# A change to a kernel

A Trainium2 kernel in raw Bass. Each change is traced through the code before it is run; then its result is given, and at the end why.

## The inputs

From the reference program:

~~~python
kernel_name = 'mk_conv_preact_d4_conv_nhwc192_1e7ddb'
~~~

The reference program's inputs, by name, type and shape:

~~~text
x: float32 [4, 64, 64, 192]
L0_conv_in_proj_weight: float32 [768, 192]
L0_conv_out_proj_weight: float32 [192, 384]
L0_conv_x_proj_weight: float32 [4, 44, 384]
L0_conv_dt_projs_weight: float32 [4, 384, 12]
L0_conv_dt_projs_bias: float32 [4, 384]
L0_conv_A_logs: float32 [1536, 16]
L0_conv_Ds: float32 [1536]
L0_conv_out_norm_weight: float32 [384]
L0_conv_out_norm_bias: float32 [384]
L1_conv_in_proj_w: float32 [768, 192]
L1_conv_conv_w: float32 [384, 1, 3, 3]
L1_conv_conv_b: float32 [384]
L1_conv_x_proj_w: float32 [4, 44, 384]
L1_conv_dt_w: float32 [4, 384, 12]
L1_conv_dt_bias: float32 [4, 384]
L1_conv_A_logs: float32 [1536, 16]
L1_conv_Ds: float32 [1536]
L1_conv_ln_w: float32 [384]
L1_conv_ln_b: float32 [384]
L1_conv_out_proj_w: float32 [192, 384]
L2_conv_in_proj_w: float32 [768, 192]
L2_conv_conv_w: float32 [384, 1, 3, 3]
L2_conv_conv_b: float32 [384]
L2_conv_x_proj_weight: float32 [4, 128, 384]
L2_conv_dt_projs_weight: float32 [4, 384, 96]
L2_conv_dt_projs_bias: float32 [4, 384]
L2_conv_A_logs: float32 [1536, 16]
L2_conv_Ds: float32 [1536]
L2_conv_ln_gamma: float32 [384]
L2_conv_ln_beta: float32 [384]
L2_conv_out_proj_w: float32 [192, 384]
L3_conv_in_proj_w: float32 [768, 192]
L3_conv_conv_w: float32 [3, 3, 1, 384]
L3_conv_conv_b: float32 [384]
L3_conv_x_proj_weight: float32 [4, 44, 384]
L3_conv_dt_projs_weight: float32 [4, 384, 12]
L3_conv_dt_projs_bias: float32 [4, 384]
L3_conv_A_logs: float32 [1536, 16]
L3_conv_Ds: float32 [1536]
L3_conv_ln_gamma: float32 [384]
L3_conv_ln_beta: float32 [384]
L3_conv_out_proj_w: float32 [192, 384]
~~~

## The kernel

This version passes the check below. Parts that the changes do not touch are left out, as marked.

~~~python
import numpy as np
import concourse.bass as bass
from concourse import mybir
from contextlib import ExitStack
F32 = mybir.dt.float32
ALU = mybir.AluOpType
ACT = mybir.ActivationFunctionType
AX = mybir.AxisListType
P = 128
IMAGES, H, W = 4, 64, 64
L = H * W
DM, DI, NS, K = 192, 384, 16, 4
GROUPS = 32
CB = 96
NCB = DM // CB
NDB = DI // P
T = 512
NCH = L // T
RW = T // W
SG = 4
NG = NS // SG
ITEMS = NG * NDB
RING = 4
TP = T + 2
PW = W + 2
TAPS = 9
PE_TAPS = 4
GN_EPS = 1e-5
LN_EPS = (1e-6, 1e-6, 1e-5, 1e-5)
RANK = (12, 12, 96)
MAX_LOG = 83.0
LN_SLACK = 2.0 ** -23
V_DTB = 0
V_D = V_DTB + K * NDB
V_ALOG = V_D + K * NDB
V_LNW = V_ALOG + K * NDB * NS
V_LNB = V_LNW + NDB
V_CB = V_LNB + NDB
V_TAP = V_CB + NDB
V_ALL = V_TAP + NDB * TAPS
def wait(eng, sem, value):
    if not (isinstance(value, int) and value <= 0):
        eng.wait_ge(sem, value)
def build(nc, x_in, ident_in, group_in, ones_in, w_in, w_out, w_xp, w_dt, vecs, out):
    ctx = ExitStack()
    with ctx:
        def sb(name, shape):
            return ctx.enter_context(nc.sbuf_tensor(name, shape, F32))
# ... lines 49 to 67 left out
        skip_w = pad[:, :, L:L + P]
        regA = sb("regA", [P, 2 * 2 * SG * T + RING * SG * TP])
        regB = sb("regB", [P, 2 * 2 * NDB * T + T + 2 * 2 * T + 2 * SG * TP])
        xT = regA[0:CB, 0:NCB * L].rearrange("p (c t) -> p c t", c=NCB)
        spare = regA[:, NCB * L:2 * NCB * L]
        bc = regA[:, 0:4 * SG * T].rearrange("p (q b n t) -> p q b n t", q=2, b=2, n=SG)
        ring = regA[:, 4 * SG * T:].rearrange("p (r n t) -> p r n t", r=RING, n=SG)
        runs = slice(1, 1 + T)
        o = 0
        dt = regB[:, o:o + 2 * NDB * T].rearrange("p (q d t) -> p q d t", q=2, d=NDB); o += 2 * NDB * T
# ... lines 78 to 95 left out
        ps = ctx.enter_context(nc.psum_tensor("ps", [P, 8, T], F32))
        xd_dram = [nc.dram_tensor(f"xd_{l}", (K, NCH, RANK[l] + 2 * NS, T), F32).ap() for l in range(3)]
        x_dram = nc.dram_tensor("x_keep", (CB, NCB, L), F32).ap()
        sems = [ctx.enter_context(nc.semaphore(f"s{i}")) for i in range(32)]
        all_sems = range(sems[0].num, sems[-1].num + 1)
        assert [s.num for s in sems] == list(all_sems)
        def image_of(ap, b):
            return ap[bass.ds(b, 1)].rearrange("o p c t -> (o p) c t")
        def chunk_stats(c, sem):
            for cb in range(NCB):
                nc.vector.bn_stats(x_stats[:, cb, bass.ds(c, 1), :].rearrange("p o s -> p (o s)"),
                                   xT[:, cb, bass.ds(c * T, T)]).then_inc(sem, 1)
        def in_order(view, k, d, n):
            at = n if k < 2 else n * -1 + (NCH - 1)
            v = view[:, d, :]
            if k % 2 == 0:
                return v[:, bass.ds(at * T, T)]
            return v.rearrange("p (h w) -> p w h", w=W)[:, bass.ds(at * RW, RW), :]
        def as_chunk(tile, k):
            return tile if k % 2 == 0 else tile.rearrange("p (w h) -> p w h", h=H)
        with nc.Block(no_gpsimd_drain=True) as block:
            loaded, = sems[:1]
            @block.sync
            def _(sp):
                sp.dma_start(ident[:], ident_in).then_inc(loaded, 16)
                sp.dma_start(group_mean[:], group_in).then_inc(loaded, 16)
                sp.dma_start(chan_mean[:], ones_in).then_inc(loaded, 16)
                sp.wait_ge(loaded, 48)
            @block.vector
            def _(dve):
                nc.vector.memset(gn_eps[:], GN_EPS)
        nc.all_engine_barrier(sems_to_clear=all_sems)
        def norm_conv(l, b):
# ... lines 129 to 133 left out
            XN_FREE, PAD_FREE = 2, 2
            CV_FREE = 2 * NDB
            DT_TAPS = TAPS - PE_TAPS
            STEP_FREE = CV_FREE * DT_TAPS
            with nc.Block(no_gpsimd_drain=True) as block:
                @block.sync
                def _(sp):
                    if l == 0:
                        for h, loaded in enumerate((x_half0, x_half1)):
                            at = slice(h * L // 2, (h + 1) * L // 2)
                            sp.dma_start(xT[:, :, at], image_of(x_in, b)[:, :, at]).then_inc(loaded, 16)
                    sp.dma_start(in_w, w_in[l]).then_inc(in_loaded, 16)
                    sp.dma_start(vec[:], vecs[l]).then_inc(w_ready, 16)
                    sp.dma_start(out_w, w_out[l]).then_inc(w_ready, 16)
                    if not last:
                        M = RANK[l] + 2 * NS
                        sp.dma_start(xp_w[:, :, :, 0:M], w_xp[l][:, 0:2]).then_inc(w_ready, 16)
                        sp.dma_start(dt_w[0:RANK[l]], w_dt[l][:, 0:2]).then_inc(w_ready, 16)
                    if l in (1, 2):
                        sp.dma_start(x_dram, xT).then_inc(x_saved, 16)
                        sp.wait_ge(x_saved, 16)
                    if l == 0:
                        sp.wait_ge(x_half0, 16)
                        sp.wait_ge(x_half1, 16)
                    sp.wait_ge(in_loaded, 16)
                    sp.wait_ge(w_ready, weights)
                @block.gpsimd
                def _(pool):
                    if conv:
                        v = pad[:].rearrange("p d (h w) -> p d h w", w=PW)
                        nc.gpsimd.memset(v[:, :, 0, :], 0.0).then_inc(border, 1)
                        nc.gpsimd.memset(v[:, :, PW - 1, :], 0.0).then_inc(border, 1)
                        nc.gpsimd.memset(v[:, :, 1:PW - 1, 0], 0.0).then_inc(border, 1)
                        nc.gpsimd.memset(v[:, :, 1:PW - 1, PW - 1], 0.0).then_inc(border, 1)
                @block.vector
                def _(dve):
                    dve.sem_inc(pad_made, PAD_FREE)
# ... lines 171 to 178 left out
                    for cb in range(NCB):
                        nc.vector.bn_aggr(gn_chan[:, cb, :],
                                          x_stats[:, cb].rearrange("p n s -> p (n s)")
                                          ).then_inc(sum_made, 1)
                    dve.wait_ge(sum_mm, 1)
                    nc.vector.tensor_scalar(gn_mean[:], ps[0:CB, 6, 0:NCB], -1.0, None,
                                            ALU.mult).then_inc(mean_made, 1)
                    dve.wait_ge(mean_made, 1)
                    nc.vector.tensor_tensor(gn_dev[:], gn_chan[:, :, 0], gn_mean[:],
                                            ALU.add).then_inc(mean_made, 1)
                    dve.wait_ge(mean_made, 2)
                    for cb in range(NCB):
                        nc.vector.scalar_tensor_tensor(
                            gn_sum[:, cb:cb + 1], gn_dev[:, cb:cb + 1], gn_dev[:, cb:cb + 1],
                            gn_chan[:, cb, 1:2], ALU.mult, ALU.add).then_inc(sq_made, 1)
                    dve.wait_ge(rstd_made, 1)
                    nc.vector.tensor_tensor(gn_bias[:], gn_mean[:], gn_rstd[:],
                                            ALU.mult).then_inc(bias_made, 1)
                    dve.wait_ge(w_ready, weights)
                    nc.vector.memset(ln_eps[:], LN_EPS[l]).then_inc(dve_own, 1)
                    dv = vec[:, V_D:V_D + K * NDB].rearrange("p (k d) -> p d k", k=K)
                    nc.vector.tensor_reduce(dsum[:], dv, AX.X, ALU.add).then_inc(dve_own, 1)
                    if last:
                        dve.wait_ge(dve_own, 2)
                        nc.vector.tensor_scalar(dsum[:], dsum[:], 1.0 / K, None, ALU.mult)
                    else:
                        al = vec[:, V_ALOG:V_ALOG + K * NDB * NS]
                        av = a_neg[:].rearrange("p k d n -> p (k d n)")
                        nc.vector.tensor_scalar(av, al, MAX_LOG, None, ALU.min).then_inc(dve_own, 1)
                    v = pad[:].rearrange("p d (h w) -> p d h w", w=PW)
                    if conv:
                        dve.wait_ge(border, 4)
                    with dve.Fori(0, NCH // 2) as j:
                        for q in range(2):
# ... lines 213 to 218 left out
                            else:
                                dst = u[:, :, bass.ds(c * T, T)]
                            nc.vector.tensor_copy(dst, src).then_inc(pad_made, 1)
                    if not last:
                        dve.wait_ge(a_made, 1)
                        nc.vector.tensor_scalar(av, av, -1.0, None, ALU.mult)
                    if not conv:
                        return
                    dve.wait_ge(pad_made, PAD_FREE + NCH)
                    with dve.Fori(0, NCH // 2) as j:
                        for q in range(2):
                            c = j * 2 + q
                            for s in range(DT_TAPS):
                                tap = PE_TAPS + s
                                for d in range(NDB):
# ... lines 234 to 241 left out
                                    else:
                                        dve.wait_ge(cv_step, STEP_FREE + c * NDB * DT_TAPS
                                                    + NDB * (s - 1) + d + 1)
                                        part = dst
                                    nc.vector.scalar_tensor_tensor(
                                        dst, src, wt, part, ALU.mult, ALU.add).then_inc(cv_step, 1)
                @block.scalar
                def _(act):
                    if conv:
                        act.sem_inc(cv_used, CV_FREE)
                    nc.scalar.preload_act_table_set("natural_log_exp_and_others")
                    act.wait_ge(var_mm, 1)
                    nc.scalar.activation(gn_rstd[:], ps[0:CB, 6, 0:NCB], ACT.Ln,
                                         bias=gn_eps[:]).then_inc(act_own, 1)
                    act.wait_ge(act_own, 1)
                    nc.scalar.activation(gn_rstd[:], gn_rstd[:], ACT.Exp,
                                         scale=-0.5).then_inc(rstd_made, 1)
                    act.wait_ge(bias_made, 1)
                    with act.Fori(0, NCH // 2) as j:
                        for q in range(2):
                            c = j * 2 + q
                            act.wait_ge(in_mm, c + 1)
                            for cb in range(NCB):
                                nc.scalar.activation(xn[:, q, cb, :], xT[:, cb, bass.ds(c * T, T)],
                                                     ACT.Identity, bias=gn_bias[:, cb:cb + 1],
                                                     scale=gn_rstd[:, cb:cb + 1]).then_inc(xn_made, 1)
                    if not last:
                        act.wait_ge(dve_own, 3)
                        av = a_neg[:].rearrange("p k d n -> p (k d n)")
                        nc.scalar.activation(av, av, ACT.Exp).then_inc(a_made, 1)
                    if not conv:
                        return
                    nc.scalar.preload_act_table_set("silu_and_others")
                    act.wait_ge(w_ready, weights)
                    for tap in range(PE_TAPS):
                        for d in range(NDB):
                            j = V_TAP + d * TAPS + tap
                            nc.scalar.activation(tap_w[:, tap, d, :], ident[:], ACT.Copy,
                                                 scale=vec[:, j:j + 1]).then_inc(tap_made, 1)
                    with act.Fori(0, NCH // 2) as j:
                        for q in range(2):
                            c = j * 2 + q
                            for d in range(NDB):
                                act.wait_ge(cv_step, STEP_FREE + c * NDB * DT_TAPS
                                            + NDB * (DT_TAPS - 1) + d + 1)
                                nc.scalar.activation(u[:, d, bass.ds(c * T, T)], cv[:, q, d, :],
                                                     ACT.Silu, bias=vec[:, V_CB + d:V_CB + d + 1]
                                                     ).then_inc(cv_used, 1)
                @block.tensor
                def _(pe):
                    pe.sem_inc(in_mm, XN_FREE)
                    pe.wait_ge(sum_made, NCB)
                    nc.tensor.matmul(ps[0:CB, 6, 0:NCB], group_mean[:], gn_chan[:, :, 0],
                                     start=True, stop=True).then_inc(sum_mm, 1)
                    pe.wait_ge(mean_made, 1)
                    pe.wait_ge(sq_made, NCB)
                    nc.tensor.matmul(ps[0:CB, 6, 0:NCB], group_mean[:], gn_sum[:],
                                     start=True, stop=True).then_inc(var_mm, 1)
                    pe.wait_ge(in_loaded, 16)
                    with pe.Fori(0, NCH // 2) as j:
                        for q in range(2):
                            c = j * 2 + q
                            pe.wait_ge(xn_made, c * NCB + NCB)
                            pe.wait_ge(pad_made, c + 1)
                            for d in range(NDB):
                                for cb in range(NCB):
                                    last_mm = nc.tensor.matmul(
                                        ps[:, 3 * q + d, :], in_w[:, cb, d * P:(d + 1) * P],
                                        xn[:, q, cb, :], start=cb == 0, stop=cb == NCB - 1)
                            last_mm.then_inc(in_mm, 1)
                    if not conv:
                        return
                    v = pad[:].rearrange("p d (h w) -> p d h w", w=PW)
                    pe.wait_ge(tap_made, PE_TAPS * NDB)
                    pe.wait_ge(border, 4)
                    pe.wait_ge(pad_made, PAD_FREE + NCH)
                    with pe.Fori(0, NCH // 2) as j:
                        for q in range(2):
                            c = j * 2 + q
                            for d in range(NDB):
                                pe.wait_ge(cv_step, c * NDB * DT_TAPS + d + 1)
                                for tap in range(PE_TAPS):
                                    last_mm = nc.tensor.matmul(
                                        ps[:, 3 * q + d, :].rearrange("p (r w) -> p r w", w=W),
                                        tap_w[:, tap, d, :],
                                        v[:, d, bass.ds(c * RW + tap // 3, RW), tap % 3:tap % 3 + W],
                                        start=tap == 0, stop=tap == PE_TAPS - 1)
                                last_mm.then_inc(cv_mm, 1)
            nc.all_engine_barrier(sems_to_clear=all_sems)
        def scan(l):
            R = RANK[l]
            M = R + 2 * NS
            (bc_q0, bc_q1, dts_loaded, padded, xd_mm, xd_copied, xd_pre, xd_stored, z_mm, z_read,
             sp_abs, sp_exp, sp_ready, sp_half, dt_made, dtu_made, b_made, a_made, scanned,
             carried, g_made, y_mm, y_kept, xw_loaded, dw_loaded) = sems[:25]
            bc_loaded = (bc_q0, bc_q1)
            Y_BANK, X_BANK = 4, 7
            PADS = 4
            PRE_FREE = 2
            COPIED = PRE_FREE + NCH
            PE_Z = 0
            ACT_SP = (3, 5, 7)
            DVE_SP = (5, 7, 9)
            POOL_SP = (None, 8, 10)
            PE_XD, ACT_XD = 5, 10
            PE_Y = 3 * NDB
            ACT_Y = (2, 3, 4)
            def chunk(k, n, half):
                return k, n, half, k * NCH + n
            def chunks(eng, step):
                for k in range(K):
                    before = chunk(k - 1, NCH - 1, NCH // 2 - 1) if k else None
                    after = chunk(k + 1, 0, 0) if k + 1 < K else None
                    step(chunk(k, 0, 0), before, chunk(k, 1, 0), 0)
                    with eng.Fori(0, NCH // 2 - 1) as j:
                        c = [chunk(k, j * 2 + i, j + i // 2) for i in range(4)]
                        step(c[1], c[0], c[2], 1)
                        step(c[2], c[1], c[3], 0)
                    step(chunk(k, NCH - 1, NCH // 2 - 1), chunk(k, NCH - 2, NCH // 2 - 1), after, 1)
            def xd_of(k, n):
                return xd_dram[l][k][bass.ds(n, 1)].rearrange("o m t -> (o m) t")
            def make_dtu(eng, c, d, par):
                k, n, _, S = c
                eng.wait_ge(dt_made, S * NDB + d + 1)
                eng.tensor_tensor(as_chunk(dtu[:, par, d, :], k), as_chunk(dt[:, par, d, :], k),
                                  in_order(u, k, d, n), ALU.mult).then_inc(dtu_made, 1)
            with nc.Block(no_gpsimd_drain=True) as block:
                @block.sync
                def _(sp):
                    def load_dts(c):
                        k, n, _, S = c
                        wait(sp, z_mm, NDB * S)
                        sp.dma_start(dts[0:R], xd_of(k, n)[0:R]).then_inc(dts_loaded, 16)
                    sp.sem_inc(xd_pre, 16 * PRE_FREE)
                    for n in range(NCH):
                        sp.wait_ge(xd_copied, PRE_FREE + n + 1)
                        sp.wait_ge(xd_pre, (PRE_FREE + n) * 16)
                        sp.dma_start(xd_of(0, n), xd_sb2[0:M, n % 2, :]).then_inc(xd_pre, 16)
                    sp.wait_ge(xd_pre, (PRE_FREE + NCH) * 16)
                    load_dts(chunk(0, 0, 0))
                    def step(this, before, after, par):
                        k, n, _, S = this
                        if isinstance(n, int) and n == 0 and 0 < k < K - 1:
                            sp.wait_ge(xd_mm, k * NCH + NCH)
                            sp.dma_start(xp_w[:, (k + 1) % 2, :, 0:M], w_xp[l][:, k + 1]
                                         ).then_inc(xw_loaded, 16)
                            sp.wait_ge(z_mm, NDB * k * NCH)
                            sp.dma_start(dt_w[0:R, (k + 1) % 2], w_dt[l][:, k + 1]
                                         ).then_inc(dw_loaded, 16)
                        if after:
                            if after[0]:
                                sp.wait_ge(xd_stored, (after[3] - NCH + 1) * 16)
                            load_dts(after)
                        for g in range(NG):
                            wait(sp, b_made, (S * NG + g - 1) * NDB)
                            wait(sp, g_made, (S * NG + g - 1) * NDB)
                            src = xd_of(k, n)[R:M].rearrange("(b g n) t -> g b n t", b=2, g=NG)[g]
                            for b in range(2):
                                sp.dma_start(bc[:, g % 2, b], src[b].partition_broadcast(P)
                                             ).then_inc(bc_loaded[g % 2], 16)
                    chunks(sp, step)
                @block.tensor
                def _(pe):
                    def project_x(k, n, bank):
                        if k > 1:
                            pe.wait_ge(xw_loaded, (k - 1) * 16)
                        for d in range(NDB):
                            mm = nc.tensor.matmul(as_chunk(ps[0:M, bank, :], k),
                                                  xp_w[:, k % 2, d, 0:M], in_order(u, k, d, n),
                                                  start=d == 0, stop=d == NDB - 1)
                        mm.then_inc(xd_mm, 1)
                    def project_dt(c, d):
                        k, n, half, S = c
                        wait(pe, z_read, (S - 1) * NDB + d + 1)
                        if d == 0:
                            if k > 1:
                                pe.wait_ge(dw_loaded, (k - 1) * 16)
                            pe.wait_ge(dts_loaded, (S + 1) * 16)
                        nc.tensor.matmul(ps[:, d, :], dt_w[0:R, k % 2, d * P:(d + 1) * P],
                                         dts[0:R], start=True, stop=True).then_inc(z_mm, 1)
                    with pe.Fori(0, NCH // 2) as j:
                        for q in range(2):
                            n = j * 2 + q
                            pe.wait_ge(xd_copied, n + 1)
                            project_x(0, n, 3 + 4 * q)
                    for d in range(NDB):
                        project_dt(chunk(0, 0, 0), d)
                    def step(this, before, after, par):
                        k, n, _, S = this
                        for i in range(ITEMS):
                            g, d = divmod(i, NDB)
                            if after and i == PE_Z:
                                for dn in range(NDB):
                                    project_dt(after, dn)
                            if i == PE_XD and k + 1 < K:
                                pe.wait_ge(xd_copied, S + COPIED)
                                project_x(k + 1, n, X_BANK)
                            if g == 0:
                                wait(pe, y_kept, (S - 1) * NDB + d + 1)
                            if i - d == PE_Y:
                                if k == 0:
                                    w, src = skip_w[:, d, :], u
                                else:
                                    w, src = ident[:], y_acc
                                    pe.wait_ge(y_kept, S * NDB)
                                nc.tensor.matmul(as_chunk(ps[:, Y_BANK + d, :], k), w,
                                                 in_order(src, k, d, n), start=False, stop=False)
                            pe.wait_ge(g_made, S * ITEMS + i + 1)
                            for s in range(SG):
                                mm = nc.tensor.matmul(ps[:, Y_BANK + d, :], ident[:],
                                                      ring[:, i % RING, s, runs],
                                                      start=g == 0 and s == 0,
                                                      stop=g == NG - 1 and s == SG - 1)
                            mm.then_inc(y_mm, 1)
                    chunks(pe, step)
                @block.scalar
                def _(act):
                    def softplus(c, d, part, par):
                        k, n, _, S = c
                        t = sp_t[:, (par + d) % 2]
                        bias = vec[:, V_DTB + k * NDB + d:V_DTB + k * NDB + d + 1]
                        z = S * NDB + d
                        if part == 0:
                            act.wait_ge(z_mm, z + 1)
                            wait(act, dt_made, z - 1)
                            if d == 0:
                                wait(act, xd_stored, ((K - 1) * NCH if k == K - 1 and not (
                                    isinstance(n, int) and n == 0) else S - 1) * 16)
                            nc.scalar.activation(t[:, 0, :], ps[:, d, :], ACT.Abs,
                                                 bias=bias).then_inc(sp_abs, 1)
                            nc.scalar.activation(dt[:, par, d, :], ps[:, d, :], ACT.Relu,
                                                 bias=bias).then_inc(z_read, 1)
                        elif part == 1:
                            act.wait_ge(sp_abs, z + 1)
                            nc.scalar.activation(t[:, 0, :], t[:, 0, :], ACT.Exp,
# ... lines 477 to 481 left out
                    def keep_last(c, i):
                        g, d = divmod(i, NDB)
                        act.wait_ge(padded, PADS + c[3] * ITEMS + i + 1)
                        nc.scalar.activation(carry[:, d, g * SG:(g + 1) * SG],
                                             ring[:, i % RING, :, T if c[0] < 2 else 1],
                                             ACT.Copy).then_inc(carried, 1)
                    def start_runs(c, i):
                        k, n, _, S = c
                        g, d = divmod(i, NDB)
                        if isinstance(n, int) and n == 0:
                            if S == 0 and i == 0:
                                act.wait_ge(padded, PADS)
                            last = decays[:, i % 2, :, 0]
                        else:
                            act.wait_ge(carried, (S - 1) * ITEMS + i + 1)
                            last = carry[:, d, g * SG:(g + 1) * SG]
                        nc.scalar.activation(ring[:, i % RING, :, 0 if k < 2 else TP - 1], last,
                                             ACT.Copy).then_inc(padded, 1)
                    def keep_y(c, d):
                        k, n, _, S = c
                        act.wait_ge(y_mm, S * ITEMS + ITEMS - NDB + d + 1)
                        nc.scalar.activation(in_order(y_acc, k, d, n),
                                             as_chunk(ps[:, Y_BANK + d, :], k),
                                             ACT.Copy).then_inc(y_kept, 1)
                    nc.scalar.preload_act_table_set("natural_log_exp_and_others")
                    act.sem_inc(xd_copied, PRE_FREE)
                    for d in range(NDB):
                        nc.scalar.activation(skip_w[:, d, :], ident[:], ACT.Copy,
                                             scale=dsum[:, d:d + 1])
                    with act.Fori(0, NCH // 2) as j:
                        for q in range(2):
                            n = j * 2 + q
                            act.wait_ge(xd_mm, n + 1)
                            act.wait_ge(xd_pre, (n + 1) * 16)
                            nc.scalar.activation(xd_sb2[0:M, q, :], ps[0:M, 3 + 4 * q, :],
                                                 ACT.Copy).then_inc(xd_copied, 1)
                    for d in range(NDB):
                        for part in range(3):
                            softplus(chunk(0, 0, 0), d, part, 0)
                    def step(this, before, after, par):
                        k, n, _, S = this
                        for i in range(ITEMS):
                            g, d = divmod(i, NDB)
                            if g == 0:
                                act.wait_ge(dt_made, S * NDB + d + 1)
                            wait(act, scanned, S * ITEMS + i - 1)
                            if i >= 2:
                                keep_last(this, i - 2)
                            elif before:
                                keep_last(before, i - 2 + ITEMS)
                            start_runs(this, i)
                            for s in range(SG):
                                nc.scalar.activation(
                                    decays[:, i % 2, s, runs], dt[:, par, d, :], ACT.Exp,
                                    scale=a_neg[:, k, d, g * SG + s:g * SG + s + 1]).then_inc(a_made, 1)
                            if before and i in ACT_Y:
                                keep_y(before, ACT_Y.index(i))
                            if after:
                                for dn, at in enumerate(ACT_SP):
                                    if i - at in range(3):
                                        softplus(after, dn, i - at, 1 - par)
                            if k + 1 < K and i == ACT_XD:
                                act.wait_ge(xd_mm, S + NCH + 1)
                                act.wait_ge(dt_made, (S + 1) * NDB + 2)
                                nc.scalar.activation(sp_t[0:M, par, 0, :], ps[0:M, X_BANK, :],
                                                     ACT.Copy).then_inc(xd_copied, 1)
                            if k + 1 < K and i == ACT_XD + 1:
                                act.wait_ge(xd_copied, S + COPIED + 1)
                                act.dma_start(xd_of(k + 1, n), sp_t[0:M, par, 0, :]).then_inc(xd_stored, 16)
                    chunks(act, step)
                    end = chunk(K - 1, NCH - 1, NCH // 2 - 1)
                    for i in (ITEMS - 2, ITEMS - 1):
                        act.wait_ge(scanned, end[3] * ITEMS + i + 1)
                        keep_last(end, i)
                    for d in range(NDB):
                        keep_y(end, d)
                @block.vector
                def _(dve):
                    def guard(c, d, par):
                        t = sp_t[:, (par + d) % 2]
                        dve.wait_ge(sp_ready, c[3] * NDB + d + 1)
                        nc.vector.scalar_tensor_tensor(t[:, 1, :], t[:, 1, :], LN_SLACK, t[:, 0, :],
                                                       ALU.add, ALU.min).then_inc(sp_half, 1)
                    def make_dt(c, d, par):
                        t = sp_t[:, (par + d) % 2]
                        dve.wait_ge(sp_half, c[3] * NDB + d + 1)
                        nc.vector.tensor_tensor(dt[:, par, d, :], t[:, 1, :], dt[:, par, d, :],
                                                ALU.add).then_inc(dt_made, 1)
                        if d == 0:
                            make_dtu(dve, c, 0, par)
                    def make_input(c, i, par):
                        g, d = divmod(i, NDB)
                        k, n, _, S = c
                        if g == 0:
                            dve.wait_ge(dtu_made, S * NDB + d + 1)
                        if d == 0:
                            dve.wait_ge(bc_loaded[g % 2], (S * 2 + g // 2 + 1) * 32)
                        wait(dve, y_mm, S * ITEMS + i - RING + 1)
                        nc.vector.tensor_tensor(
                            ring[:, i % RING, :, runs], dtu[:, par, d:d + 1, :].to_broadcast([P, SG, T]),
                            bc[:, g % 2, 0], ALU.mult).then_inc(b_made, 1)
                    for edge in (0, TP - 1):
                        nc.vector.memset(ring[:, :, :, edge], 0.0).then_inc(padded, 1)
                        nc.vector.memset(decays[:, :, :, edge], 0.0).then_inc(padded, 1)
                    for d in range(NDB):
                        guard(chunk(0, 0, 0), d, 0)
                        make_dt(chunk(0, 0, 0), d, 0)
                    make_input(chunk(0, 0, 0), 0, 0)
                    def step(this, before, after, par):
                        k, n, _, S = this
                        for i in range(ITEMS):
                            g, d = divmod(i, NDB)
                            dve.wait_ge(b_made, S * ITEMS + i + 1)
                            dve.wait_ge(padded, PADS + S * ITEMS + i + 1)
                            dve.wait_ge(a_made, (S * ITEMS + i + 1) * SG)
                            h = ring[:, i % RING].rearrange("p n t -> p (n t)")
                            decay = decays[:, i % 2].rearrange("p n t -> p (n t)")
                            if k >= 2:
                                h, decay = h[:, ::-1], decay[:, ::-1]
                            nc.vector.tensor_tensor_scan(h, decay, h, 0.0, ALU.mult,
                                                         ALU.add).then_inc(scanned, 1)
                            if i + 1 < ITEMS:
                                make_input(this, i + 1, par)
                            elif after:
                                make_input(after, 0, 1 - par)
                            if after:
                                for dn, at in enumerate(DVE_SP):
                                    if i == at:
                                        guard(after, dn, 1 - par)
                                    if i == at + 1:
                                        make_dt(after, dn, 1 - par)
                    chunks(dve, step)
                @block.gpsimd
                def _(pool):
                    for d in range(1, NDB):
                        make_dtu(pool, chunk(0, 0, 0), d, 0)
                    def step(this, before, after, par):
                        S = this[3]
                        for i in range(ITEMS):
                            g, d = divmod(i, NDB)
                            if d == 0:
                                pool.wait_ge(bc_loaded[g % 2], (S * 2 + g // 2 + 1) * 32)
                            pool.wait_ge(carried, S * ITEMS + i + 1)
                            nc.gpsimd.tensor_tensor(ring[:, i % RING, :, runs],
                                                    ring[:, i % RING, :, runs],
                                                    bc[:, g % 2, 1], ALU.mult).then_inc(g_made, 1)
                            if after and i in POOL_SP:
                                make_dtu(pool, after, POOL_SP.index(i), 1 - par)
                    chunks(pool, step)
            nc.all_engine_barrier(sems_to_clear=all_sems)
        def out_proj(l, b):
            last = l == 3
            (in_loaded, x_half0, x_half1, out_loaded, ys_half, ys_made, ss_half, ss_made,
             stats_made, x_out, xn_made, in_mm, z_made, y_made, mean_mm, yc_made, sq_made, var_mm,
             ln_made, rs_made, yn_made, aff_made, gate_made, out_mm, res_made) = sems[:25]
            XN_FREE, Z_FREE, YC_FREE, RES_FREE = 2, 2, 2, 2
            PAIRS = NCH // 2
            with nc.Block(no_gpsimd_drain=True) as block:
                @block.sync
                def _(sp):
                    if not last:
                        kept = image_of(x_in, b) if l == 0 else x_dram
                        sp.dma_start(in_w, w_in[l]).then_inc(in_loaded, 16)
                        for h, loaded in enumerate((x_half0, x_half1)):
                            at = slice(h * L // 2, (h + 1) * L // 2)
                            sp.dma_start(xT[:, :, at], kept[:, :, at]).then_inc(loaded, 16)
                        sp.dma_start(out_w, w_out[l]).then_inc(out_loaded, 16)
                        for loaded in (in_loaded, x_half0, x_half1, out_loaded):
                            sp.wait_ge(loaded, 16)
                    else:
                        sp.wait_ge(res_made, RES_FREE + NCH)
                        sp.dma_start(image_of(out, b), xT).then_inc(x_out, 16)
                        sp.wait_ge(x_out, 16)
                @block.tensor
                def _(pe):
                    pe.sem_inc(in_mm, XN_FREE)
                    if not last:
                        pe.wait_ge(in_loaded, 16)
                    with pe.Fori(0, NCH // 2) as j:
                        for q in range(2):
                            c = j * 2 + q
                            pe.wait_ge(xn_made, c * NCB + NCB)
                            pe.wait_ge(z_made, c + 1)
                            for d in range(NDB):
                                for cb in range(NCB):
                                    mm = nc.tensor.matmul(
                                        ps[:, 3 * q + d, :], in_w[:, cb, DI + d * P:DI + (d + 1) * P],
                                        xn[:, q, cb, :], start=cb == 0, stop=cb == NCB - 1)
                            mm.then_inc(in_mm, 1)
                    pe.wait_ge(z_made, Z_FREE + NCH)
                    if not last:
                        pe.wait_ge(out_loaded, 16)
                    def mean_of(c, q):
                        pe.wait_ge(yc_made, c + 1)
                        pe.wait_ge(ys_made, c + 1)
                        nc.tensor.matmul(ps[:, q, :], chan_mean[:], y_sum[:, q, :],
                                         start=True, stop=True).then_inc(mean_mm, 1)
                    pe.sem_inc(yc_made, YC_FREE)
                    def variance(p):
                        for q in range(2):
                            pe.wait_ge(ss_made, 2 * p + q + 1)
                            wait(pe, ln_made, 2 * p + q - 1)
                            nc.tensor.matmul(ps[:, 2 + q, :], chan_mean[:], sq_sum[:, q, :],
                                             start=True, stop=True).then_inc(var_mm, 1)
                    for c in range(4):
                        mean_of(c, c % 2)
                        if c == 1:
                            variance(0)
                    for p in range(PAIRS):
                        if p + 1 < PAIRS:
                            variance(p + 1)
                        for q in range(2):
                            c = 2 * p + q
                            if q == 1 and p + 2 < PAIRS:
                                mean_of(c + 3, 0)
                                mean_of(c + 4, 1)
                            if last:
                                pe.wait_ge(aff_made, c * NDB + NDB)
                            else:
                                pe.wait_ge(gate_made, c + 1)
                            pe.wait_ge(res_made, c + 1)
                            for cb in range(NCB):
                                for d in range(NDB):
                                    mm = nc.tensor.matmul(
                                        ps[0:CB, 4 + 2 * q + cb, :], out_w[:, d, cb * CB:(cb + 1) * CB],
                                        yc[:, c % 4, d, :], start=d == 0, stop=d == NDB - 1)
                            mm.then_inc(out_mm, 1)
                @block.scalar
                def _(act):
                    def normalise(c, q):
                        act.wait_ge(in_mm, c + 1)
                        for cb in range(NCB):
                            nc.scalar.activation(xn[:, q, cb, :], xT[:, cb, bass.ds(c * T, T)],
                                                 ACT.Identity, bias=gn_bias[:, cb:cb + 1],
                                                 scale=gn_rstd[:, cb:cb + 1]).then_inc(xn_made, 1)
                    def silu(c, q):
                        act.wait_ge(in_mm, XN_FREE + c + 1)
                        if last:
                            wait(act, y_made, (c - 1) * NDB)
                            dst = sq[:, q]
                        else:
                            dst = u[:, :, bass.ds(c * T, T)]
                        nc.scalar.activation(dst, ps[:, 3 * q:3 * q + NDB, :],
                                             ACT.Silu).then_inc(z_made, 1)
# ... lines 726 to 745 left out
                    def squares(p):
                        for q in range(2):
                            c = 2 * p + q
                            act.wait_ge(yc_made, YC_FREE + c + 1)
                            wait(act, ss_made, c - 1)
                            nc.scalar.activation(sq[:, q], yc[:, c % 4], ACT.Square).then_inc(sq_made, 1)
# ... lines 752 to 773 left out
                    for p in range(PAIRS - 1):
                        normalise_y(p + 1)
                        if p + 2 < PAIRS:
                            squares(p + 2)
                @block.vector
                def _(dve):
                    if last:
                        with dve.Fori(0, NCH // 2) as j:
                            for q in range(2):
                                c = j * 2 + q
                                dve.wait_ge(z_made, Z_FREE + c + 1)
                                for d in range(NDB):
                                    nc.vector.scalar_tensor_tensor(
                                        y_acc[:, d, bass.ds(c * T, T)], u[:, d, bass.ds(c * T, T)],
                                        dsum[:, d:d + 1], sq[:, q, d, :], ALU.mult,
                                        ALU.mult).then_inc(y_made, 1)
                    dve.sem_inc(res_made, RES_FREE)
                    if last:
# ... lines 792 to 795 left out
                    def sum_y(c, q):
                        y = y_acc[:, :, bass.ds(c * T, T)]
                        nc.vector.tensor_tensor(y_sum[:, q, :], y[:, 0], y[:, 1],
                                                ALU.add).then_inc(ys_half, 1)
                        dve.wait_ge(ys_half, c + 1)
                        nc.vector.tensor_tensor(y_sum[:, q, :], y_sum[:, q, :], y[:, 2],
                                                ALU.add).then_inc(ys_made, 1)
                    def centre(c, y):
                        dve.wait_ge(mean_mm, c + 1)
                        wait(dve, out_mm, c - 3)
                        nc.vector.tensor_tensor(
                            yc[:, y], y_acc[:, :, bass.ds(c * T, T)],
                            ps[:, y % 2:y % 2 + 1, :].to_broadcast([P, NDB, T]),
                            ALU.subtract).then_inc(yc_made, 1)
                    def scale_y(p):
                        for q in range(2):
                            c = 2 * p + q
                            dve.wait_ge(rs_made, c + 1)
                            nc.vector.tensor_tensor(
                                yc[:, c % 4], yc[:, c % 4], rs[:, q:q + 1, :].to_broadcast([P, NDB, T]),
                                ALU.mult).then_inc(yn_made, 1)
                    for p in range(2):
                        for c in (2 * p, 2 * p + 1):
# ... lines 819 to 822 left out
                    for p in range(PAIRS):
# ... lines 824 to 828 left out
                        for q in range(2):
                            c = 2 * p + q
                            dve.wait_ge(out_mm, c + 1)
                            xc = xT[:, :, bass.ds(c * T, T)]
                            nc.vector.tensor_tensor(xc, xc, ps[0:CB, 4 + 2 * q:6 + 2 * q, :],
                                                    ALU.add).then_inc(res_made, 1)
                            if p + 2 < PAIRS:
                                centre(c + 4, c % 4)
                            if not last:
                                dve.wait_ge(res_made, RES_FREE + c + 1)
                                chunk_stats(c, stats_made)
                @block.gpsimd
                def _(pool):
                    if not last:
                        pool.wait_ge(z_made, Z_FREE + NCH)
                    def sum_squares(p):
                        for q in range(2):
                            c = 2 * p + q
                            pool.wait_ge(sq_made, c + 1)
                            wait(pool, var_mm, c - 1)
                            nc.gpsimd.tensor_tensor(sq_sum[:, q, :], sq[:, q, 0, :], sq[:, q, 1, :],
                                                    ALU.add).then_inc(ss_half, 1)
                            pool.wait_ge(ss_half, c + 1)
                            nc.gpsimd.tensor_tensor(sq_sum[:, q, :], sq_sum[:, q, :], sq[:, q, 2, :],
                                                    ALU.add).then_inc(ss_made, 1)
                    sum_squares(0)
                    sum_squares(1)
                    def gate(p):
                        for c in (2 * p, 2 * p + 1):
                            pool.wait_ge(aff_made, c * NDB + NDB)
                            nc.gpsimd.tensor_tensor(yc[:, c % 4], yc[:, c % 4],
                                                    u[:, :, bass.ds(c * T, T)],
                                                    ALU.mult).then_inc(gate_made, 1)
                    if not last:
                        gate(0)
                    for p in range(PAIRS - 1):
                        if not last:
                            gate(p + 1)
                        if p + 2 < PAIRS:
                            sum_squares(p + 2)
# ... lines 869 to 875 left out
def _blocks(a, blocks, axis):
    s = a.shape
    a = a.reshape(s[:axis] + (blocks, s[axis] // blocks) + s[axis + 1:])
    return np.ascontiguousarray(np.moveaxis(a, axis + 1, 0))
def kernel(**inputs):
# ... lines 881 to 902 left out
        def of(key):
            return a[f"L{l}_conv_{key}"]
# ... lines 905 to 924 left out
    ap = {name: nc.dram_tensor(name + "_in", v.shape, mybir.dt.from_np(v.dtype),
                               kind="ExternalInput").ap() for name, v in arrays.items()}
    out = nc.dram_tensor("x_out", (IMAGES, CB, NCB, L), F32, kind="ExternalOutput").ap()
# ... lines 928 to 935 left out
~~~

## The check

Each version is built for the chip and then run in the instruction-level simulator with its race detector on. The run must end, and the outputs must be finite and agree with the reference within bounds. A version can fail by a data race, a semaphore race, a deadlock, NaN or inf, wrong values, a read of memory that it has not written, or a refusal by the build. The simulator fills memory that was never written with NaN and refuses most reads of bytes that still belong to an earlier tile.

## Change 1, to the kernel above

~~~diff
--- before.py
+++ after.py
@@ -342,7 +342,7 @@
             PE_Z = 0
             ACT_SP = (3, 5, 7)
             DVE_SP = (5, 7, 9)
-            POOL_SP = (None, 8, 10)
+            DVE_DTU = (0, 1, 2)
             PE_XD, ACT_XD = 5, 10
             PE_Y = 3 * NDB
             ACT_Y = (2, 3, 4)
@@ -567,8 +567,8 @@
                         dve.wait_ge(sp_half, c[3] * NDB + d + 1)
                         nc.vector.tensor_tensor(dt[:, par, d, :], t[:, 1, :], dt[:, par, d, :],
                                                 ALU.add).then_inc(dt_made, 1)
-                        if d == 0:
-                            make_dtu(dve, c, 0, par)
+                        if d in DVE_DTU:
+                            make_dtu(dve, c, d, par)
                     def make_input(c, i, par):
                         g, d = divmod(i, NDB)
                         k, n, _, S = c
@@ -580,6 +580,13 @@
                         nc.vector.tensor_tensor(
                             ring[:, i % RING, :, runs], dtu[:, par, d:d + 1, :].to_broadcast([P, SG, T]),
                             bc[:, g % 2, 0], ALU.mult).then_inc(b_made, 1)
+                    def weigh(c, i):
+                        g = i // NDB
+                        S = c[3]
+                        dve.wait_ge(bc_loaded[g % 2], (S * 2 + g // 2 + 1) * 32)
+                        dve.wait_ge(carried, S * ITEMS + i + 1)
+                        nc.vector.tensor_tensor(ring[:, i % RING, :, runs], ring[:, i % RING, :, runs],
+                                                bc[:, g % 2, 1], ALU.mult).then_inc(g_made, 1)
                     for edge in (0, TP - 1):
                         nc.vector.memset(ring[:, :, :, edge], 0.0).then_inc(padded, 1)
                         nc.vector.memset(decays[:, :, :, edge], 0.0).then_inc(padded, 1)
@@ -604,6 +611,7 @@
                                 make_input(this, i + 1, par)
                             elif after:
                                 make_input(after, 0, 1 - par)
+                            weigh(this, i)
                             if after:
                                 for dn, at in enumerate(DVE_SP):
                                     if i == at:
@@ -611,23 +619,6 @@
                                     if i == at + 1:
                                         make_dt(after, dn, 1 - par)
                     chunks(dve, step)
-                @block.gpsimd
-                def _(pool):
-                    for d in range(1, NDB):
-                        make_dtu(pool, chunk(0, 0, 0), d, 0)
-                    def step(this, before, after, par):
-                        S = this[3]
-                        for i in range(ITEMS):
-                            g, d = divmod(i, NDB)
-                            if d == 0:
-                                pool.wait_ge(bc_loaded[g % 2], (S * 2 + g // 2 + 1) * 32)
-                            pool.wait_ge(carried, S * ITEMS + i + 1)
-                            nc.gpsimd.tensor_tensor(ring[:, i % RING, :, runs],
-                                                    ring[:, i % RING, :, runs],
-                                                    bc[:, g % 2, 1], ALU.mult).then_inc(g_made, 1)
-                            if after and i in POOL_SP:
-                                make_dtu(pool, after, POOL_SP.index(i), 1 - par)
-                    chunks(pool, step)
             nc.all_engine_barrier(sems_to_clear=all_sems)
         def out_proj(l, b):
             last = l == 3
~~~

### Trace

1. Hunks in order.
   - Constants: `POOL_SP` is removed and `DVE_DTU = (0, 1, 2)` added.
   - `make_dt`: `make_dtu(dve, c, d, par)` now runs for d = 0, 1, 2, touching `dtu`, `dt`, `u` and `dtu_made`.
   - New `weigh(c, i)` on the vector queue: reads and writes `ring[:, i % RING, :, runs]`, reads `bc[:, g % 2, 1]`, waits on `bc_loaded` and `carried`, increments `g_made`.
   - DVE `step`: `weigh(this, i)` sits after `make_input` and before the `guard`/`make_dt` loop.
   - The whole gpsimd block goes, with its `dtu` products, its `g_made` increments and its `bc_loaded` and `carried` waits.

2. Names and operands. Does anything still use `POOL_SP`? Its only printed uses were in the removed block. `weigh` has two SBUF inputs of shape [P, SG, T], both on all 128 partitions, so both start in quadrant 0; the Trainium skill's hang between Vector instructions needs inputs in different quadrants. No PSUM operand is involved. Legal.

3. `dtu` in the prologue. For d = 0, 1, 2 the vector queue runs `guard`, `make_dt`, then `make_dtu`, which waits `dt_made >= d + 1`. Its own preceding `make_dt` meets that wait. `dtu_made` reaches 1, 2, 3 in the order of d. `make_input` at g == 0 waits `dtu_made >= S * NDB + d + 1`, so item 2 of S = 0 needs 3, which is there. This closes. Previously two engines raised `dtu_made`; now one does, which only tightens the order.

4. Counts of `g_made`. The old block raised it once per item; `weigh` does the same, ITEMS = 12 per chunk. PE waits `g_made >= S * ITEMS + i + 1`, and SP waits `(S * NG + g - 1) * NDB`, so both totals stay reachable as numbers. What changes is when: the increment now sits inside the vector queue, whose later instructions cannot start until the `carried` wait is met.

5. What does `weigh(this, i)` need? `dve.wait_ge(carried, S * ITEMS + i + 1)` needs `keep_last` for item i. In the Activation `step`, that call is `if i >= 2: keep_last(this, i - 2)`, so item i is kept at Activation iteration i + 2. The Activation queue must therefore finish all of iteration i + 1 first. Question: does iteration i + 1 wait for something that DVE issues only after `weigh(i)`?

6. First trips, S = 0, `before` None, `after` = chunk(0, 1, 0) with S = 1.
   - DVE iteration 0: waits `b_made >= 1`, `padded >= 5`, `a_made >= 4`; scan 0 gives `scanned` = 1; `make_input(1)`; then `weigh(0)` waits `carried >= 1`.
   - Activation iteration 1: `wait(act, scanned, 0)` is skipped; `start_runs(1)` and four decays follow.
   - Activation iteration 2 waits `scanned >= 1`, met, then `keep_last(0)` waits `padded >= 5`, met, and `carried` becomes 1. `weigh(0)` runs.
   The pattern holds when iteration i + 1 has no other dependence on DVE.

7. Middle trips, i = 1 to 5, with the softplus insertions. `ACT_SP = (3, 5, 7)`: d = 0 runs parts 0, 1, 2 at iterations 3, 4, 5; d = 1 at 5, 6, 7; d = 2 at 7, 8, 9.
   - Iteration 3, d = 0: z = 1 * 3 + 0 = 3. It waits `z_mm >= 4`, supplied by PE's `project_dt(after, dn)` at its i = 0, and `dt_made >= 2`. The prologue left `dt_made` = 3. The `xd_stored` value is (S - 1) * 16 = 0, skipped.
   - Iteration 5, d = 1: z = 4, waits `dt_made >= 3`, met.
   - Iteration 6 runs only d = 1 part 1, whose printed wait is on `sp_abs`, raised by the same queue.
   The end of part 1 and all of part 2 are left out; nothing is assumed about them beyond the printed lines.

8. Do the ring and `bc` allow DVE to reach i = 6? `make_input(6)` at DVE iteration 5 waits `bc_loaded[0] >= (0 * 2 + 1 + 1) * 32 = 64`. SP issues the g = 2 loads after `b_made >= 3` and `g_made >= 3`, both met after `weigh(2)`. It also waits `y_mm >= 6 - 4 + 1 = 3`, met by PE after `g_made >= 3`. `make_input(7)` waits `y_mm >= 4`, met after `weigh(3)`. PE's i = 5 `project_x` waits `xd_copied >= 0 + 10`, and the Activation prologue made 2 + 8 = 10. So nothing printed stops DVE before i = 6.

9. DVE iteration 6, S = 0. Order on the queue: scan 6, `make_input(7)`, `weigh(this, 6)`, then, since `DVE_SP[0] + 1 == 6`, `make_dt(after, 0, 1 - par)`. `weigh(6)` waits `carried >= 7`, hence `keep_last` of item 6 at Activation iteration 8, hence all of iteration 7.

10. Activation iteration 7: the loop `if i - at in range(3)` runs d = 1 part 2, then d = 2 part 0 (7 - 7 = 0). Here z = 1 * 3 + 2 = 5, and `wait(act, dt_made, z - 1)` asks `dt_made >= 4`. Who raises it to 4? `dt_made` is incremented only in `make_dt`; the prologue gave 3, and the fourth is `make_dt(after, 0)` at DVE iteration 6, behind `weigh(6)`.

11. The cycle: DVE stands at `weigh(6)` for `carried` = 7; Activation stands in iteration 7 for `dt_made` = 4; the fourth increment is behind DVE's wait. Does another engine break it? `carried` comes only from `keep_last` on Activation. The Trainium skill states that the Vector and Scalar queues are strict FIFO, so neither passes its blocked instruction. In the old code the multiply waited on Pool, leaving DVE free to issue `make_dt(after, 0)`.

12. Does it depend on the schedule? No: at S = 0 the values are plain integers, 3 below 4 and 6 below 7, whatever the speeds. Later chunks have the same shape, with (S + 1) * 3 against (S + 1) * 3 + 1.

13. Remaining places. At `ACT_XD` = 10 Activation waits `dt_made >= (S + 1) * NDB + 2`, raised by `make_dt(after, 1)` at DVE iteration 8 after `weigh(8)`, which needs iteration 9 only; that one would close. On memory, scan i, the carry copy and `weigh(i)` are chained by `scanned` and `carried`, and reuse of a `ring` slot is held by `y_mm`, so no unordered access appears before the stop.

14. Weighing: the one fault found is the mutual wait between `weigh(6)` and softplus d = 2 part 0, met in the first chunk of the first scan on every schedule. The forecast is a deadlock.

Verdict before the run: it deadlocks (chance of passing: 3 in 100).

### Result

The version deadlocked.

~~~text
DeadlockException: Deadlock detected!
simulate(): machine quiescent with 45 timeline(s) still parked — deadlock:
  core 0 I-1373: parked on SemWait { wait: SyncWait { sync_type: semaphore, id: 120, ant_name: Some("s20"), wait_mode: sem_ge_imm, wait_value: Some(7), wait_reg: None }, receive_overhead_ns: 29 }
  core 0 I-3415: parked on SemWait { wait: SyncWait { sync_type: semaphore, id: 114, ant_name: Some("s14"), wait_mode: sem_ge_imm, wait_value: Some(4), wait_reg: None }, receive_overhead_ns: 8 }
[cut]
~~~

## Trying a fix

Steps 9 to 11 found it: I-1373, parked on s20 (`carried`) for 7, is `weigh(6)`; I-3415, parked on s14 (`dt_made`) for 4, is softplus d = 2. The message is cut. The repair must issue `make_dt(after, 0)` before `weigh(6)`, hence `weigh` last in the iteration.

~~~diff
--- before.py
+++ after.py
@@ -612,5 +612,4 @@
                             elif after:
                                 make_input(after, 0, 1 - par)
-                            weigh(this, i)
                             if after:
                                 for dn, at in enumerate(DVE_SP):
@@ -619,4 +618,5 @@
                                     if i == at + 1:
                                         make_dt(after, dn, 1 - par)
+                            weigh(this, i)
                     chunks(dve, step)
             nc.all_engine_barrier(sems_to_clear=all_sems)
~~~

`make_dt(after, 0)` now raises `dt_made` to 4 before `weigh(6)` waits, so Activation iteration 7 ends and iteration 8 supplies `carried` = 7. The guards at 5, 7 and 9 need softplus parts of those same iterations, already completed for the preceding `weigh`. At a chunk's end, items 10 and 11 are kept in the next chunk's iterations 0 and 1, which need only scans already issued. The risk left is a wait in the left-out softplus lines or a hidden race. Chance of passing: 88 in 100.

The patched version passed the check.

The run confirms the cure, in the simulator only, not on a chip. The cause's "s20 (`carried`)" is false: `carried` is s19 and s20 is `g_made`, so that wait is PE's for item 6, since SP waits on `g_made` only for multiples of 3. The forecast's "need only scans" omits `dt_made`; its guard claim guesses at left-out lines. Given up: `weigh` ahead of guards and `make_dt`. The cause's "must" looks too strong: setting the last `ACT_SP` entry to 8, so that item 6 is kept before softplus d = 2 starts, looks like another repair, untested.

## Why change 1 failed

The rule is from the Trainium skill: the Scalar and Vector queues are strict FIFO, so an instruction behind an unmet wait cannot supply what the awaited engine needs; the code supplies the cycle. In the original kernel Pool made the wait on `carried`, so DVE could go on to `make_dt`. A chip would hang too (not run).

The trace in hindsight. The forecast of the trace was right; steps 9 to 11 decided it. The message shows the Activation side and PE starved of item 6; the DVE wait itself is not among the printed lines. Step 8 passes over `guard(after, 0)` at DVE iteration 5, whose `sp_ready` wait is likely met by left-out softplus lines; the message does not show it met, since PE's wait shows only that `weigh(5)` ran, which stands ahead of that guard in the failing version. The patched version keeps `guard` at iteration 5, now ahead of `weigh(5)`, and passes, which bears it out. Step 13's "that one would close" also rests on left-out softplus lines; the patched version puts `make_dt(after, 1)` ahead of `weigh(8)`, so its result does not test it.

To carry over. When work moves from its own in-order queue onto a shared one, check each added wait against what the shared queue must still issue for the awaited engine to reach its increment.
